# Start-up rework of the DLRM tower kernel: dummy matmuls on the TensorEngine, paced loads of the interaction kernel and weights, and a new pair layout for the "second" slots

A Trainium2 kernel in raw Bass, reviewed for correctness before it was run.

## The reference

~~~python
import numpy as np
import jax
import jax.numpy as jnp
def _softmax(x, axis=-1):
    return jax.nn.softmax(x, axis=axis)
def _gelu(x):
    return jax.nn.gelu(x, approximate=True)
def _silu(x):
    return jax.nn.silu(x)
def _sigmoid(x):
    return jax.nn.sigmoid(x)
def _layernorm(x, axis=-1, eps=1e-05):
    m = jnp.mean(x, axis=axis, keepdims=True)
    v = jnp.var(x, axis=axis, keepdims=True)
    return (x - m) / jnp.sqrt(v + eps)
def _scatter_add(tgt, idx, src, axis=0):
    return tgt.at[idx].add(src)
def _segment_sum(src, seg, n):
    return jax.ops.segment_sum(src, seg, n)
kernel_name = 'mk_dlrm_tower_d1_rec_r8_17b2c2'
def setup_inputs(seed: int=0):
    np.random.seed(seed)
    _w = jnp.asarray
    def _rec_inputs():
        import jax
        import jax.numpy as jnp
        _tk = jax.random.key(seed)
        dense_ctx = jax.random.normal(jax.random.fold_in(_tk, 190), (2048, 16), jnp.float32)
        ids = jnp.stack([jax.random.randint(jax.random.fold_in(_tk, 200 + f), (2048,), 0, v, jnp.int32) for f, v in enumerate([1000, 125000, 12500, 1250, 12500, 125000, 1000, 12500, 125000, 1000, 1000, 1250, 12500, 12500, 1250, 1000, 1250, 12500, 1250, 12500, 1000, 1000, 1000, 12500, 1250, 1250, 1250, 1000, 1250, 1000, 1000, 1000])], axis=1)
        tbl_0 = 0.05 * jax.random.normal(jax.random.fold_in(_tk, 500 + 0), (1000, 64), jnp.float32)
        tbl_1 = 0.05 * jax.random.normal(jax.random.fold_in(_tk, 500 + 1), (125000, 64), jnp.float32)
        tbl_2 = 0.05 * jax.random.normal(jax.random.fold_in(_tk, 500 + 2), (12500, 64), jnp.float32)
        tbl_3 = 0.05 * jax.random.normal(jax.random.fold_in(_tk, 500 + 3), (1250, 64), jnp.float32)
        tbl_4 = 0.05 * jax.random.normal(jax.random.fold_in(_tk, 500 + 4), (12500, 64), jnp.float32)
        tbl_5 = 0.05 * jax.random.normal(jax.random.fold_in(_tk, 500 + 5), (125000, 64), jnp.float32)
        tbl_6 = 0.05 * jax.random.normal(jax.random.fold_in(_tk, 500 + 6), (1000, 64), jnp.float32)
        tbl_7 = 0.05 * jax.random.normal(jax.random.fold_in(_tk, 500 + 7), (12500, 64), jnp.float32)
        tbl_8 = 0.05 * jax.random.normal(jax.random.fold_in(_tk, 500 + 8), (125000, 64), jnp.float32)
        tbl_9 = 0.05 * jax.random.normal(jax.random.fold_in(_tk, 500 + 9), (1000, 64), jnp.float32)
        tbl_10 = 0.05 * jax.random.normal(jax.random.fold_in(_tk, 500 + 10), (1000, 64), jnp.float32)
        tbl_11 = 0.05 * jax.random.normal(jax.random.fold_in(_tk, 500 + 11), (1250, 64), jnp.float32)
        tbl_12 = 0.05 * jax.random.normal(jax.random.fold_in(_tk, 500 + 12), (12500, 64), jnp.float32)
        tbl_13 = 0.05 * jax.random.normal(jax.random.fold_in(_tk, 500 + 13), (12500, 64), jnp.float32)
        tbl_14 = 0.05 * jax.random.normal(jax.random.fold_in(_tk, 500 + 14), (1250, 64), jnp.float32)
        tbl_15 = 0.05 * jax.random.normal(jax.random.fold_in(_tk, 500 + 15), (1000, 64), jnp.float32)
        tbl_16 = 0.05 * jax.random.normal(jax.random.fold_in(_tk, 500 + 16), (1250, 64), jnp.float32)
        tbl_17 = 0.05 * jax.random.normal(jax.random.fold_in(_tk, 500 + 17), (12500, 64), jnp.float32)
        tbl_18 = 0.05 * jax.random.normal(jax.random.fold_in(_tk, 500 + 18), (1250, 64), jnp.float32)
        tbl_19 = 0.05 * jax.random.normal(jax.random.fold_in(_tk, 500 + 19), (12500, 64), jnp.float32)
        tbl_20 = 0.05 * jax.random.normal(jax.random.fold_in(_tk, 500 + 20), (1000, 64), jnp.float32)
        tbl_21 = 0.05 * jax.random.normal(jax.random.fold_in(_tk, 500 + 21), (1000, 64), jnp.float32)
        tbl_22 = 0.05 * jax.random.normal(jax.random.fold_in(_tk, 500 + 22), (1000, 64), jnp.float32)
        tbl_23 = 0.05 * jax.random.normal(jax.random.fold_in(_tk, 500 + 23), (12500, 64), jnp.float32)
        tbl_24 = 0.05 * jax.random.normal(jax.random.fold_in(_tk, 500 + 24), (1250, 64), jnp.float32)
        tbl_25 = 0.05 * jax.random.normal(jax.random.fold_in(_tk, 500 + 25), (1250, 64), jnp.float32)
        tbl_26 = 0.05 * jax.random.normal(jax.random.fold_in(_tk, 500 + 26), (1250, 64), jnp.float32)
        tbl_27 = 0.05 * jax.random.normal(jax.random.fold_in(_tk, 500 + 27), (1000, 64), jnp.float32)
        tbl_28 = 0.05 * jax.random.normal(jax.random.fold_in(_tk, 500 + 28), (1250, 64), jnp.float32)
        tbl_29 = 0.05 * jax.random.normal(jax.random.fold_in(_tk, 500 + 29), (1000, 64), jnp.float32)
        tbl_30 = 0.05 * jax.random.normal(jax.random.fold_in(_tk, 500 + 30), (1000, 64), jnp.float32)
        tbl_31 = 0.05 * jax.random.normal(jax.random.fold_in(_tk, 500 + 31), (1000, 64), jnp.float32)
        _rk = jax.random.fold_in(_tk, 7)
        W_top1 = 0.0441942 * jax.random.normal(jax.random.fold_in(_tk, 801), (512, 512), jnp.float32)
        W_top2 = 0.0441942 * jax.random.normal(jax.random.fold_in(_tk, 802), (512, 256), jnp.float32)
        W_top3 = 0.0625 * jax.random.normal(jax.random.fold_in(_tk, 803), (256, 1), jnp.float32)
        b_top1 = jnp.zeros((512,), jnp.float32)
        b_top2 = jnp.zeros((256,), jnp.float32)
        return (dense_ctx, ids, tbl_0, tbl_1, tbl_2, tbl_3, tbl_4, tbl_5, tbl_6, tbl_7, tbl_8, tbl_9, tbl_10, tbl_11, tbl_12, tbl_13, tbl_14, tbl_15, tbl_16, tbl_17, tbl_18, tbl_19, tbl_20, tbl_21, tbl_22, tbl_23, tbl_24, tbl_25, tbl_26, tbl_27, tbl_28, tbl_29, tbl_30, tbl_31, W_top1, b_top1, W_top2, b_top2, W_top3)
    dense_ctx, ids, tbl_0, tbl_1, tbl_2, tbl_3, tbl_4, tbl_5, tbl_6, tbl_7, tbl_8, tbl_9, tbl_10, tbl_11, tbl_12, tbl_13, tbl_14, tbl_15, tbl_16, tbl_17, tbl_18, tbl_19, tbl_20, tbl_21, tbl_22, tbl_23, tbl_24, tbl_25, tbl_26, tbl_27, tbl_28, tbl_29, tbl_30, tbl_31, W_top1, b_top1, W_top2, b_top2, W_top3 = _rec_inputs()
    def _L0_rec_setup():
        import jax, jax.numpy as jnp
        import numpy as np
        B = 256
        NUM_FIELDS = 32
        EMBED = 64
        P = NUM_FIELDS * (NUM_FIELDS - 1) // 2
        _ROW, _COL = np.triu_indices(NUM_FIELDS, k=1)
        ROW_IDX = jnp.asarray(_ROW, dtype=jnp.int32)
        COL_IDX = jnp.asarray(_COL, dtype=jnp.int32)
        key = jax.random.key(seed)
        k1, k2 = jax.random.split(key)
        emb_inputs = jax.random.normal(k1, (B, NUM_FIELDS, EMBED), dtype=jnp.float32)
        fan_in = P * EMBED
        fan_out = EMBED
        std = float(np.sqrt(2.0 / (fan_in + fan_out)))
        kernel = jax.random.normal(k2, (EMBED, P, EMBED), dtype=jnp.float32) * std
        return {'emb_inputs': emb_inputs, 'kernel': kernel}
    _L0_rec_all = _L0_rec_setup()
    _L0_rec_in = {k: v for k, v in _L0_rec_all.items() if k in ('kernel',)}
    del _L0_rec_all
    return {'dense_ctx': dense_ctx, 'ids': ids, 'tbl_0': tbl_0, 'tbl_1': tbl_1, 'tbl_2': tbl_2, 'tbl_3': tbl_3, 'tbl_4': tbl_4, 'tbl_5': tbl_5, 'tbl_6': tbl_6, 'tbl_7': tbl_7, 'tbl_8': tbl_8, 'tbl_9': tbl_9, 'tbl_10': tbl_10, 'tbl_11': tbl_11, 'tbl_12': tbl_12, 'tbl_13': tbl_13, 'tbl_14': tbl_14, 'tbl_15': tbl_15, 'tbl_16': tbl_16, 'tbl_17': tbl_17, 'tbl_18': tbl_18, 'tbl_19': tbl_19, 'tbl_20': tbl_20, 'tbl_21': tbl_21, 'tbl_22': tbl_22, 'tbl_23': tbl_23, 'tbl_24': tbl_24, 'tbl_25': tbl_25, 'tbl_26': tbl_26, 'tbl_27': tbl_27, 'tbl_28': tbl_28, 'tbl_29': tbl_29, 'tbl_30': tbl_30, 'tbl_31': tbl_31, 'W_top1': W_top1, 'b_top1': b_top1, 'W_top2': W_top2, 'b_top2': b_top2, 'W_top3': W_top3, 'L0_rec_kernel': _L0_rec_in['kernel']}
def reference(dense_ctx, ids, tbl_0, tbl_1, tbl_2, tbl_3, tbl_4, tbl_5, tbl_6, tbl_7, tbl_8, tbl_9, tbl_10, tbl_11, tbl_12, tbl_13, tbl_14, tbl_15, tbl_16, tbl_17, tbl_18, tbl_19, tbl_20, tbl_21, tbl_22, tbl_23, tbl_24, tbl_25, tbl_26, tbl_27, tbl_28, tbl_29, tbl_30, tbl_31, W_top1, b_top1, W_top2, b_top2, W_top3, L0_rec_kernel):
    import jax
    import jax.numpy as jnp
    def _L0_rec_ref(emb_inputs, kernel):
        import jax, jax.numpy as jnp
        import numpy as np
        B = 256
        NUM_FIELDS = 32
        EMBED = 64
        P = NUM_FIELDS * (NUM_FIELDS - 1) // 2
        _ROW, _COL = np.triu_indices(NUM_FIELDS, k=1)
        ROW_IDX = jnp.asarray(_ROW, dtype=jnp.int32)
        COL_IDX = jnp.asarray(_COL, dtype=jnp.int32)
        p = emb_inputs[:, ROW_IDX]
        q = emb_inputs[:, COL_IDX]
        return jnp.einsum('bne,hne,bnh->bn', p, kernel, q)
    e = jnp.stack([tbl_0[ids[:, 0]], tbl_1[ids[:, 1]], tbl_2[ids[:, 2]], tbl_3[ids[:, 3]], tbl_4[ids[:, 4]], tbl_5[ids[:, 5]], tbl_6[ids[:, 6]], tbl_7[ids[:, 7]], tbl_8[ids[:, 8]], tbl_9[ids[:, 9]], tbl_10[ids[:, 10]], tbl_11[ids[:, 11]], tbl_12[ids[:, 12]], tbl_13[ids[:, 13]], tbl_14[ids[:, 14]], tbl_15[ids[:, 15]], tbl_16[ids[:, 16]], tbl_17[ids[:, 17]], tbl_18[ids[:, 18]], tbl_19[ids[:, 19]], tbl_20[ids[:, 20]], tbl_21[ids[:, 21]], tbl_22[ids[:, 22]], tbl_23[ids[:, 23]], tbl_24[ids[:, 24]], tbl_25[ids[:, 25]], tbl_26[ids[:, 26]], tbl_27[ids[:, 27]], tbl_28[ids[:, 28]], tbl_29[ids[:, 29]], tbl_30[ids[:, 30]], tbl_31[ids[:, 31]]], axis=1)
    z = _L0_rec_ref(e, L0_rec_kernel)
    z = z.reshape(z.shape[0], -1)
    h = jnp.concatenate([z, dense_ctx], axis=1)
    h = jnp.maximum(h @ W_top1 + b_top1, 0.0)
    h = jnp.maximum(h @ W_top2 + b_top2, 0.0)
    y = h @ W_top3
    return y
_drawn_inputs = setup_inputs
def setup_inputs(seed=0):
    import zlib
    import numpy as np
    out = dict(_drawn_inputs(seed))
    spreads = {'b_top1': (0.0, 0.1), 'b_top2': (0.0, 0.1)}
    factors = {'tbl_0': 8.0,
     'tbl_1': 8.0,
     'tbl_2': 8.0,
     'tbl_3': 8.0,
     'tbl_4': 8.0,
     'tbl_5': 8.0,
     'tbl_6': 8.0,
     'tbl_7': 8.0,
     'tbl_8': 8.0,
     'tbl_9': 8.0,
     'tbl_10': 8.0,
     'tbl_11': 8.0,
     'tbl_12': 8.0,
     'tbl_13': 8.0,
     'tbl_14': 8.0,
     'tbl_15': 8.0,
     'tbl_16': 8.0,
     'tbl_17': 8.0,
     'tbl_18': 8.0,
     'tbl_19': 8.0,
     'tbl_20': 8.0,
     'tbl_21': 8.0,
     'tbl_22': 8.0,
     'tbl_23': 8.0,
     'tbl_24': 8.0,
     'tbl_25': 8.0,
     'tbl_26': 8.0,
     'tbl_27': 8.0,
     'tbl_28': 8.0,
     'tbl_29': 8.0,
     'tbl_30': 8.0,
     'tbl_31': 8.0,
     'L0_rec_kernel': 8.0}
    for name, (base, spread) in spreads.items():
        noise = np.random.default_rng([zlib.crc32(name.encode()), seed]).standard_normal(out[name].shape)
        drawn = base * np.exp(spread * noise) if base else spread * noise
        out[name] = jnp.asarray(drawn.astype(out[name].dtype))
    for name, factor in factors.items():
        out[name] = (out[name] * factor).astype(out[name].dtype)
    return out
~~~

## The kernel before

This version passed the check below.

~~~python
from contextlib import ExitStack
import concourse.bass as bass
from concourse import mybir
ALU = mybir.AluOpType
ACT = mybir.ActivationFunctionType
AX_X = mybir.AxisListType.X
F32 = mybir.dt.float32
I32 = mybir.dt.int32
U32 = mybir.dt.uint32
P = 128
BANK = 512
GF = 8
GS = GF // 2
T_RING = 3
SHARED_RING = 6
TURNED_RING = 8
BURST = 4
SUM_LAG = (5, 6, 6, 8)
LAST_SUM_LAG = 3
REDUCE_LAG = (2, 2, 3, 2, 4, 1, 2, 1)
QUAD = 32
ORDER = ("first second",
         "cross0 turned0 turned0 cross0 first second",
         "turned0 turned1 cross0 turned1 cross0 turned1 turned0 turned1 first second",
         "cross0 turned1 turned2 cross0 cross1 turned2 turned0 turned1 turned2 turned0 cross1 turned2 first second")
PAUSE_AFTER = 4
EVAC_LEAD_0 = 3
EVAC_LEAD = 1
LAYER_LEAD = 0
DVE_SHARE = {"cross": 6, "first": 7, "second": 7}
LAST_SHARE = {30: 11, 31: 7}
K_LEAD = 3
TR_STEP = (-2, 0, 0, 16)
Z_STEP = 7
MLP_STEP = {("l1", 0): (1, 10), ("l1", 1): (1, 22), ("l1", 2): (1, 26), ("l1", 3): (2, 6),
            ("l2", 0): (2, 10), ("l2", 1): (2, 22), ("l3", 0): (2, 25)}
LAST_PAIR_STEP = {("l1", 0): (1, 9), ("l1", 1): (1, 17), ("l1", 2): (1, 23), ("l1", 3): (2, 1),
                  ("l2", 0): (2, 2), ("l2", 1): (2, 6), ("l3", 0): (2, 9)}
LAST_STEP = {("l1", 0): (1, 13), ("l1", 1): (1, 14), ("l1", 2): (1, 19), ("l1", 3): (1, 20),
             ("l2", 0): (1, 22), ("l2", 1): (1, 25), ("l3", 0): (1, 27)}
def plan(fields):
    slots = []
    for h in range(fields // GF):
        f = [GF * h + x for x in range(GF)]
        n = 0
        for word in ORDER[h].split():
            if word[:-1] in ("cross", "turned"):
                kind, g, a = word[:-1], int(word[-1]), n // h
                new, old = f[2 * a:2 * a + 2], [GF * g + x for x in range(GF)]
                n += 1
                if kind == "cross":
                    slots.append(((kind, g, h, a), [[(new[x], j) for j in old] for x in (0, 1)]))
                else:
                    slots.append(((kind, g, h, a), [[(i, j) for i in old[x::2] for j in new] for x in (0, 1)]))
            elif word == "first":
                slots.append(((word, h, h, GS - 1), [[(i, j) for i in (f[x], f[x + 2]) for j in f[4:8]] for x in (0, 1)]))
            else:
                slots.append(((word, h, h, GS - 1),
                              [[(f[i + 4 * k], f[j + 4 * k]) for k in (0, 1) for i, j in ((2, 1), (0, 2), (0, 3))],
                               [(f[i + 4 * k], f[j + 4 * k]) for k in (0, 1) for i, j in ((1, 0), (3, 1), (3, 2))]]))
    return slots
def bank_of(kind, x):
    return 1 - x if kind == "second" else x
def placed(kind, halves):
    return halves[1] + halves[0] if kind == "second" else halves[0] + halves[1]
def runs(pairs):
    out = []
    for m, (i, _) in enumerate(pairs):
        if out and out[-1][0] == i:
            out[-1][2] += 1
        else:
            out.append([i, m, 1])
    return out
def z_columns(slots):
    at, k, columns = 0, 0, []
    for (kind, *_), halves in slots:
        n = len(halves[0]) + len(halves[1])
        if kind == "turned":
            columns.append([2 * P + q % 2 * P + q // 2 * QUAD + 2 * k + j for q in range(n // 2) for j in (0, 1)])
            k += 1
        else:
            columns.append(list(range(at, at + n)))
            at += n
    return columns, list(range(at, 2 * P))
def dlrm_tower(nc, dense, ids, tables, W1, b1, W2, b2, W3, KT, out):
    B, DC = dense.shape
    NF = len(tables)
    D = tables[0].shape[1]
    H1, H2 = W2.shape
    TILES = B // P
    NP = NF * (NF - 1) // 2
    GROUPS = NF // GF
    KC = W1.shape[0] // P
    M1, M2 = H1 // P, H2 // P
    SLOTS = plan(NF)
    NS = len(SLOTS)
    SIZE = [len(halves[0]) + len(halves[1]) for _, halves in SLOTS]
    K_AT = [sum(SIZE[:s]) for s in range(NS)]
    UPRIGHT = [s for s in range(NS) if SLOTS[s][0][0] != "turned"]
    TURNED = [s for s in range(NS) if SLOTS[s][0][0] == "turned"]
    Z_COLUMNS, DENSE_AT = z_columns(SLOTS)
    ZB = KC - 2
    assert sum(SIZE) == NP and NP + DC == KC * P and KC == 4 and 2 * D == P and TILES % 2 == 0
    assert sorted(sum(Z_COLUMNS, DENSE_AT)) == list(range(KC * P))
    assert 2 * len(TURNED) == QUAD and len(TURNED) % BURST == 0 and len(UPRIGHT) % 2 == 0 and SHARED_RING % 2 == 0
    FIRST_BLOCK = 1 + max(n for n, s in enumerate(UPRIGHT) if Z_COLUMNS[s][0] < P)
    STEPS = TILES * NS
    first_right = [min(s for s, (k, _) in enumerate(SLOTS) if k[2] == g) for g in range(GROUPS)]
    first_own = [min(s for s, (k, _) in enumerate(SLOTS) if k[1] == k[2] == g) for g in range(GROUPS)]
    pairs = [{(min(x), max(x)) for half in halves for x in half} for _, halves in SLOTS]
    assert len(set().union(*pairs)) == NP
    last_right = [max(s for s, (k, _) in enumerate(SLOTS) if k[2] == g) for g in range(GROUPS)]
    MLPS = [(x, x + 1) for x in range(0, TILES - 2, 2)] + [(TILES - 2,), (TILES - 1,)]
    MLP_OF = {t: x for x, tiles in enumerate(MLPS) for t in tiles}
    REDUCES = [[tuple(UPRIGHT[n:n + 2]) for n in range(0, len(UPRIGHT), 2)] for t in range(TILES)]
    REDUCES[-1][-1:] = [(s,) for s in UPRIGHT[-2:]]
    reduces_by = {}
    for t in range(TILES):
        for n, some in enumerate(REDUCES[t]):
            lag = REDUCE_LAG[n] if t < TILES - 1 else 1
            reduces_by.setdefault(NS * t + some[-1] + lag, []).append((t, some))
    def reduces_of(n):
        t, n = divmod(n, len(UPRIGHT))
        return sum(map(len, REDUCES[:t])) + sum(UPRIGHT.index(some[0]) < n for some in (REDUCES[t] if t < TILES else []))
    upright_at = {(t, s): len(UPRIGHT) * t + n for t in range(TILES) for n, s in enumerate(UPRIGHT)}
    turned_at = {(t, s): len(TURNED) * t + n for t in range(TILES) for n, s in enumerate(TURNED)}
    bursts = len(TURNED) // BURST
    burst_at = {NS * t + TURNED[BURST * n + BURST - 1] + (LAST_SUM_LAG if t == TILES - 1 else SUM_LAG[n]): (t, n)
                for t in range(TILES) for n in range(bursts)}
    assert len(burst_at) == TILES * bursts
    evac_at = {NS * t + TURNED[-1] + SUM_LAG[-1]: t for t in range(TILES - 1)}
    STACKS = GROUPS * GS
    UNITS = [[range(0, GS), *(range(x, x + 1) for x in range(GS, STACKS))]]
    UNITS += [[range(GS * g, GS * g + GS) for g in range(GROUPS)]] * (TILES - 1)
    def unit_of(t, stack):
        return next(n for n, unit in enumerate(UNITS[t]) if stack in unit)
    turns = []
    for n, unit in enumerate(UNITS[0]):
        g, a = unit[0] // GS, unit[0] % GS
        turns.append((first_right[g] + g * a - 1, "tr", 0, n))
    for t in range(1, TILES):
        for g in range(GROUPS):
            turns.append((NS * t + TR_STEP[g], "tr", t, g))
    for t in range(TILES - 1):
        turns.append((NS * (t + 1) + Z_STEP, "z", t, 0))
    for x, tiles in enumerate(MLPS[:-1]):
        for (what, m), at in (LAST_STEP if len(tiles) == 1 else LAST_PAIR_STEP if tiles[-1] == TILES - 3 else MLP_STEP).items():
            turns.append((NS * (tiles[-1] + at[0]) + at[1], what, x, m))
    turns.sort(key=lambda x: x[0])
    turn_at = {use[1:]: n for n, use in enumerate(turns)}
    for x, tiles in enumerate(MLPS[:-1]):
        order = [turn_at["z", t, 0] for t in tiles] + [turn_at["l1", x, m] for m in range(M1)]
        order += [turn_at["l2", x, m] for m in range(M2)] + [turn_at["l3", x, 0]]
        assert order == sorted(order) and (x == 0 or turn_at["l2", x - 1, M2 - 1] < turn_at["l1", x, 0])
    layers = [n for n, (_, what, *_) in enumerate(turns) if what not in ("tr", "z")]
    assert all(later[0] > turns[n][0] for n in layers for later in turns[n + 1:n + 2])
    turns_by = {}
    for n, (at, *use) in enumerate(turns):
        turns_by.setdefault(at, []).append((n, *use))
    ring = []
    for at in range(-1, STEPS):
        if at >= 0:
            ring.append(at)
        ring += [-1 - n for n, use in enumerate(turns) if use[0] == at]
    place_in_ring = {x: n for n, x in enumerate(ring)}
    assert len(ring) == STEPS + len(turns) and ring[-3:] == [STEPS - 3, STEPS - 2, STEPS - 1]
    ctx = ExitStack()
    with ctx:
        def sb(name, shape, dt):
            return ctx.enter_context(nc.sbuf_tensor(name, shape, dt))
        def sem(name):
            return ctx.enter_context(nc.semaphore(name))
        kst = sb("kst", [P, NP * D // 2], F32)
        E = sb("E", [P, 2, NF, D], F32)
        eT = sb("eT", [P, 2, NF // 2, P], F32)
        prod = sb("prod", [P, SHARED_RING, 2 * BANK], F32)
        prod_t = sb("prod_t", [P, TURNED_RING, 2 * BANK], F32)
        z = sb("z", [P, 2, ZB * P], F32)
        zT = sb("zT", [P, 2, KC, 2 * P], F32)
        h1T = sb("h1T", [P, M1, 2 * P], F32)
        h2T = sb("h2T", [P, M2, 2 * P], F32)
        w1 = sb("w1", [P, KC, H1], F32)
        w2 = sb("w2", [P, M1, H2], F32)
        w3 = sb("w3", [P, M2], F32)
        b1c = sb("b1c", [P, M1], F32)
        b2c = sb("b2c", [P, M2], F32)
        ident = sb("ident", [P, P], F32)
        ones = sb("ones", [P, 2 * QUAD - 2], F32)
        idx = sb("idx", [P, TILES, NF], I32)
        y = sb("y", [1, 2, 2 * P], F32)
        pause = sb("pause", [P, BANK], F32)
        T = ctx.enter_context(nc.psum_tensor("T", [P, T_RING, 2 * BANK], F32))
        psZ = ctx.enter_context(nc.psum_tensor("psZ", [P, 2, BANK], F32))
        idx_first = sem("idx_first")
        idx_rest = sem("idx_rest")
        gathered_0 = [sem(f"gathered_0_{x}") for x in range(STACKS)]
        gathered = [[sem(f"gathered{u}_{g}") for g in range(GROUPS)] for u in range(2)]
        dense_in = [sem(f"dense_in{u}") for u in range(2)]
        weights_in = sem("weights_in")
        k_in = [sem(f"k_in{s}") for s in range(NS)]
        ident_0 = sem("ident_0")
        ident_1 = sem("ident_1")
        ones_0 = sem("ones_0")
        ones_1 = sem("ones_1")
        paused = sem("paused")
        turn_done = sem("turn_done")
        turn_out = sem("turn_out")
        half_done = sem("half_done")
        t_ready = sem("t_ready")
        mult_done = sem("mult_done")
        dve_reduced = sem("dve_reduced")
        act_reduced = sem("act_reduced")
        summed = sem("summed")
        z_block_out = sem("z_block_out")
        tail_pe = sem("tail_pe")
        tail_act = sem("tail_act")
        tail_dve = sem("tail_dve")
        y_out = [sem(f"y_out{u}") for u in range(2)]
        def share(t, s):
            return LAST_SHARE.get(s, DVE_SHARE[SLOTS[s][0][0]]) if t == TILES - 1 else DVE_SHARE[SLOTS[s][0][0]]
        ends = [T[:, x % T_RING, BANK * y:BANK * y + P] for x in range(len(ring) - 3, len(ring)) for y in (0, 1)]
        Z_OUT, L1_OUT = (ends[0], ends[4]), (psZ[:, TILES % 2, 0:P], ends[1], ends[2], ends[3])
        L2_OUT, L3_OUT = (ends[5], psZ[:, (TILES - 1) % 2, 0:P]), ends[0]
        LAST_ZT = (len(MLPS) - 1) % 2
        def k_cols(s):
            return slice(K_AT[s] * D // 2, (K_AT[s] + SIZE[s]) * D // 2)
        def place(t, s):
            return prod[:, upright_at[t, s] % SHARED_RING, :]
        def place_turned(t, s):
            return prod_t[:, turned_at[t, s] % TURNED_RING, :]
        def s_ring(t, s):
            return place_in_ring[NS * t + s] % T_RING
        def two_banks(n):
            return T[:, place_in_ring[-1 - n] % T_RING, :].rearrange("p (x c) -> p x c", x=2)
        block = ctx.enter_context(nc.Block())
        @block.sync
        def _(sp):
            def load_k(s):
                sp.dma_start(kst[:, k_cols(s)], KT[:, k_cols(s)]).then_inc(k_in[s], 16)
            def load_dense(t):
                to = z[:, t % 2, DENSE_AT[0]:DENSE_AT[0] + DC]
                sp.dma_start(to, dense[bass.ts(t, P), :]).then_inc(dense_in[t % 2], 16)
            def store_y(x):
                start, size = MLPS[x][0] * P, len(MLPS[x]) * P
                sp.dma_start(out[:, start:start + size], y[:, x % 2, 0:size]).then_inc(y_out[x % 2], 16)
            sp.dma_start(idx[:, 0, :], ids[0:P, :]).then_inc(idx_first, 16)
            for s in range(NS):
                stack = GS * SLOTS[s][0][2] + SLOTS[s][0][3] - K_LEAD
                if SLOTS[s][0][2] > 0 and (stack < 0 or SLOTS[s][0][2:] != SLOTS[s - 1][0][2:]):
                    sp.wait_ge(gathered_0[max(0, stack)], 16 * 2)
                load_k(s)
                if s == first_own[1]:
                    sp.dma_start(idx[:, 1:TILES, :], ids[P:B, :].rearrange("(t p) f -> p t f", p=P)).then_inc(idx_rest, 16)
            load_dense(0)
            load_dense(1)
            sp.wait_ge(gathered_0[STACKS - 1], 16 * 2)
            sp.dma_start(w1[:, :, :], W1.rearrange("(k p) m -> p k m", p=P)).then_inc(weights_in, 16)
            sp.dma_start(w2[:, :, :], W2.rearrange("(k p) m -> p k m", p=P)).then_inc(weights_in, 16)
            sp.dma_start(w3[:, :], W3).then_inc(weights_in, 16)
            sp.dma_start(b1c[:, :], b1).then_inc(weights_in, 16)
            sp.dma_start(b2c[:, :], b2).then_inc(weights_in, 16)
            for t in range(TILES):
                if t >= 1 and t + 1 < TILES:
                    sp.wait_ge(turn_done, turn_at["z", t - 1, 0] + 1)
                    load_dense(t + 1)
                for x, tiles in enumerate(MLPS[:-1]):
                    if NS * t <= turns[turn_at["l3", x, 0]][0] < NS * (t + 1):
                        sp.wait_ge(turn_out, turn_at["l3", x, 0] + 1)
                        store_y(x)
            sp.wait_ge(tail_act, 6)
            store_y(len(MLPS) - 1)
            for u in range(2):
                sp.wait_ge(y_out[u], 16 * len(MLPS[u::2]))
        @block.gpsimd
        def _(pool):
            def gather(t, f):
                u, g = t % 2, f // GF
                if t == 0 and f == 0:
                    pool.wait_ge(idx_first, 16)
                if t == 1 and f == 0:
                    pool.wait_ge(idx_rest, 16)
                if t >= 1 and NS * (t - 1) + f > 0:
                    pool.wait_ge(mult_done, NS * (t - 1) + f)
                nc.gpsimd.indirect_dma_start(
                    out=E[:, u, f, :], out_offset=None, in_=tables[f],
                    in_offset=bass.IndirectOffsetOnAxis(ap=idx[:, t, f:f + 1].bitcast(U32), axis=0),
                ).then_inc(gathered[u][g] if t else gathered_0[f // 2], 16)
            def keep_apart(n):
                if n > 0:
                    pool.wait_ge(paused, n)
                nc.gpsimd.memset(pause[:, :], 0.0).then_inc(paused, 1)
            nc.gpsimd.memset(ident[:, :], 0.0).then_inc(ident_0, 1)
            for f in range(GF):
                gather(0, f)
                if f % PAUSE_AFTER == PAUSE_AFTER - 1:
                    keep_apart(f // PAUSE_AFTER)
            pool.wait_ge(ident_0, 1)
            nc.gpsimd.affine_select(out=ident[:, :], in_=ident[:, :], compare_op=ALU.not_equal, fill=1.0,
                                    base=0, pattern=[[-1, P]], channel_multiplier=1).then_inc(ident_1, 1)
            for f in range(GF, NF):
                gather(0, f)
                if f % PAUSE_AFTER == PAUSE_AFTER - 1:
                    keep_apart(f // PAUSE_AFTER)
            for t in range(1, TILES):
                for f in range(NF):
                    gather(t, f)
        @block.scalar
        def _(act):
            def empty(n, what, t, m):
                act.wait_ge(turn_done, n + 1)
                if what in ("tr", "z"):
                    if what == "tr":
                        unit = UNITS[t][m]
                        blocks, to = len(unit), eT[:, t % 2, unit[0]:unit[-1] + 1, :]
                    else:
                        at = MLPS[MLP_OF[t]].index(t) * P
                        blocks, to = ZB, zT[:, MLP_OF[t] % 2, 0:ZB, at:at + P]
                    last = nc.scalar.activation(to.rearrange("p k (x b) -> p x k b", b=D),
                                                two_banks(n)[:, :, 0:blocks * D].rearrange("p x (k b) -> p x k b", b=D), ACT.Copy)
                else:
                    x, size = t, len(MLPS[t]) * P
                    source = two_banks(n)[:, :, 0:size // 2]
                    def halves(o):
                        return o.rearrange("p (x b) -> p x b", x=2)
                    if what == "l1":
                        last = nc.scalar.activation(halves(h1T[:, m, 0:size]), source, ACT.Relu, bias=b1c[:, m:m + 1])
                    elif what == "l2":
                        last = nc.scalar.activation(halves(h2T[:, m, 0:size]), source, ACT.Relu, bias=b2c[:, m:m + 1])
                    else:
                        if x >= 2:
                            act.wait_ge(y_out[x % 2], 16 * (x // 2))
                        last = nc.scalar.activation(halves(y[:, x % 2, 0:size]), source[0:1], ACT.Copy)
                last.then_inc(turn_out, 1)
            def evacuate_block(t):
                at = MLPS[MLP_OF[t]].index(t) * P
                act.wait_ge(summed, bursts * (t + 1))
                nc.scalar.activation(zT[:, MLP_OF[t] % 2, ZB:KC, at:at + P], psZ[:, t % 2, 0:2 * P].rearrange("p (k b) -> p k b", b=P), ACT.Copy).then_inc(z_block_out, 1)
            def reduce(t, s):
                act.wait_ge(mult_done, NS * t + s + 1)
                if s == UPRIGHT[0] and t >= 2:
                    act.wait_ge(turn_done, turn_at["z", t - 2, 0] + 1)
                for m in range(share(t, s), SIZE[s]):
                    x = place(t, s)[:, m * D:(m + 1) * D]
                    last = nc.scalar.activation(x, x, ACT.Copy, accum_out=z[:, t % 2, Z_COLUMNS[s][m]:Z_COLUMNS[s][m] + 1])
                last.then_inc(act_reduced, 1)
            empty_by, step = {}, -1
            for n, (at, *use) in enumerate(turns):
                step = max(step, at - (EVAC_LEAD_0 if at < NS else LAYER_LEAD if n in layers else EVAC_LEAD))
                empty_by.setdefault(step, []).append((n, *use))
            first_layer = True
            for n, *use in empty_by.get(-1, []):
                empty(n, *use)
            for t in range(TILES):
                for s in range(NS):
                    if NS * t + s in evac_at:
                        evacuate_block(evac_at[NS * t + s])
                    for n, what, x, m in empty_by.get(NS * t + s, []):
                        if what == "l1" and first_layer:
                            act.wait_ge(weights_in, 5 * 16)
                            first_layer = False
                        empty(n, what, x, m)
                    if (t, s) in upright_at:
                        reduce(t, s)
                    if (t, s) == (TILES - 1, NS - 3):
                        act.wait_ge(tail_pe, 1)
                        nc.scalar.activation(zT[:, LAST_ZT, 0, 0:P], Z_OUT[0], ACT.Copy).then_inc(tail_act, 1)
                        evacuate_block(TILES - 1)
            act.wait_ge(tail_pe, 2)
            nc.scalar.activation(zT[:, LAST_ZT, 1, 0:P], Z_OUT[1], ACT.Copy).then_inc(tail_act, 1)
            for m in (0, 2):
                act.wait_ge(tail_pe, 3 + m)
                nc.scalar.activation(h1T[:, m, 0:P], L1_OUT[m], ACT.Relu, bias=b1c[:, m:m + 1]).then_inc(tail_act, 1)
            act.wait_ge(tail_pe, 3 + M1)
            nc.scalar.activation(h2T[:, 0, 0:P], L2_OUT[0], ACT.Relu, bias=b2c[:, 0:1]).then_inc(tail_act, 1)
            act.wait_ge(tail_pe, 3 + M1 + M2)
            act.wait_ge(y_out[LAST_ZT], 16 * ((len(MLPS) - 1) // 2))
            nc.scalar.activation(y[:, LAST_ZT, 0:P], L3_OUT[0:1], ACT.Copy).then_inc(tail_act, 1)
        @block.vector
        def _(dve):
            def multiply(t, s):
                (kind, g, h, a), _ = SLOTS[s]
                u = t % 2
                dve.wait_ge(t_ready, NS * t + s + 1)
                if kind == "turned":
                    if t == 0 or s == first_right[h] or SLOTS[s - 1][0][0] != "turned":
                        dve.wait_ge(turn_out, turn_at["tr", t, unit_of(t, GS * h + a)] + 1)
                    n = turned_at[t, s] - TURNED_RING
                    if n >= 0:
                        dve.wait_ge(summed, n // BURST + 1)
                    j = (GF * h) // 2 + a
                    nc.vector.tensor_tensor(place_turned(t, s).rearrange("p (q b) -> p q b", b=P),
                                            T[:, s_ring(t, s), :].rearrange("p (q b) -> p q b", b=P),
                                            eT[:, u, j:j + 1, :].broadcast_to([P, 2 * GS, P]), ALU.mult).then_inc(mult_done, 1)
                    return
                if s == first_own[h]:
                    if t == 0:
                        for x in range(GS * h, GS * h + GS):
                            dve.wait_ge(gathered_0[x], 16 * 2)
                    else:
                        dve.wait_ge(gathered[u][h], 16 * GF * ((t + 1) // 2))
                before = upright_at[t, s] - SHARED_RING + 1
                if before > 0:
                    dve.wait_ge(act_reduced, before)
                    dve.wait_ge(dve_reduced, reduces_of(before))
                p = place(t, s)[:, 0:SIZE[s] * D].rearrange("p (x m h) -> p x m h", x=2, h=D)
                ts = T[:, s_ring(t, s), :].rearrange("p (x m h) -> p x m h", x=2, h=D)
                right = E[:, u, GF * g:GF * g + GF, :]
                if kind == "cross":
                    last = nc.vector.tensor_tensor(p, ts, right.unsqueeze(1).broadcast_to([P, 2, GF, D]), ALU.mult)
                elif kind == "first":
                    rights = right[:, 4:8, :].rearrange("p f h -> p (f h)").unsqueeze(1).broadcast_to([P, 4, 4 * D])
                    last = nc.vector.tensor_tensor(place(t, s).rearrange("p (k m) -> p k m", k=4),
                                                   T[:, s_ring(t, s), :].rearrange("p (k m) -> p k m", k=4), rights, ALU.mult)
                else:
                    rights = bass.AP(right.tensor, right.offset, [list(right.ap[0]), [D, 2], [4 * D, 2], [1, 3 * D]])
                    last = nc.vector.tensor_tensor(p.rearrange("p x (k m) h -> p x k (m h)", k=2),
                                                   ts[:, :, 0:6, :].rearrange("p x (k m) h -> p x k (m h)", k=2), rights, ALU.mult)
                last.then_inc(mult_done, 1)
            def reduce(t, some):
                k, at = share(t, some[0]), Z_COLUMNS[some[0]][0]
                by = Z_COLUMNS[some[-1]][0] - at if len(some) > 1 else P
                for n, s in enumerate(some):
                    assert share(t, s) == k and Z_COLUMNS[s][:k] == list(range(at + n * by, at + n * by + k))
                dve.wait_ge(mult_done, NS * t + some[-1] + 1)
                ring = upright_at[t, some[0]] % SHARED_RING
                p = prod[:, ring:ring + len(some), 0:k * D].rearrange("p x (n h) -> p x n h", h=D)
                to = z[:, t % 2, at:at + k]
                nc.vector.tensor_reduce(bass.AP(to.tensor, to.offset, [list(to.ap[0]), [by, len(some)], [1, k]]), p, AX_X, ALU.add).then_inc(dve_reduced, 1)
            nc.vector.memset(ones[:, :], 0.0).then_inc(ones_0, 1)
            dve.wait_ge(ones_0, 1)
            for x in (0, 1):
                nc.vector.memset(ones[x * D:x * D + D, QUAD - 2 + x:QUAD - 1 + x], 1.0).then_inc(ones_1, 1)
            for at in range(STEPS + 1):
                t, s = at // NS, at % NS
                if at < STEPS:
                    multiply(t, s)
                    if s == UPRIGHT[0] and t >= 2:
                        dve.wait_ge(turn_done, turn_at["z", t - 2, 0] + 1)
                for t, some in reduces_by.get(at, []):
                    reduce(t, some)
            def relu(o, x, bias):
                nc.vector.tensor_scalar(o, x, bias, 0.0, ALU.add, ALU.max).then_inc(tail_dve, 1)
            for m in (1, 3):
                dve.wait_ge(tail_pe, 3 + m)
                relu(h1T[:, m, 0:P], L1_OUT[m], b1c[:, m:m + 1])
            dve.wait_ge(tail_pe, 4 + M1)
            relu(h2T[:, 1, 0:P], L2_OUT[1], b2c[:, 1:2])
        @block.tensor
        def _(pe):
            def free_place(at):
                if at >= T_RING:
                    x = ring[at - T_RING]
                    if x >= 0:
                        pe.wait_ge(mult_done, x + 1)
                    else:
                        pe.wait_ge(turn_out, -x)
            def transpose_rows(o, source):
                for x in (0, 1):
                    rows = slice(x * D, x * D + D)
                    last = nc.tensor.matmul(o[:, x, :], source[rows], ident[rows, rows], is_transpose=True, start=True, stop=True)
                return last
            def use_turn(n, what, t, m):
                at = place_in_ring[-1 - n]
                free_place(at)
                banks = two_banks(n)
                if what == "tr":
                    if t > 0:
                        pe.wait_ge(gathered[t % 2][m], 16 * GF * ((t + 1) // 2))
                    for k, x in enumerate(UNITS[t][m]):
                        if t == 0:
                            pe.wait_ge(gathered_0[x], 16 * 2)
                        last = transpose_rows(banks[:, :, k * D:(k + 1) * D], E[:, t % 2, 2 * x:2 * x + 2, :].rearrange("p f h -> p (f h)"))
                elif what == "z":
                    pe.wait_ge(dve_reduced, reduces_of(len(UPRIGHT) * (t + 1)))
                    pe.wait_ge(act_reduced, len(UPRIGHT) * (t + 1))
                    pe.wait_ge(dense_in[t % 2], 16 * (t // 2 + 1))
                    for k in range(ZB):
                        last = transpose_rows(banks[:, :, k * D:(k + 1) * D], z[:, t % 2, k * P:(k + 1) * P])
                else:
                    wait_inputs(what, t, m)
                    dense_half(n, what, t, m, 0).then_inc(half_done, 1)
                    return
                last.then_inc(turn_done, 1)
            def change_over(n, what, x, m):
                pe.wait_ge(half_done, layers.index(n) + 1)
                dense_half(n, what, x, m, 1).then_inc(turn_done, 1)
            def layer(part, banks, half, w, source, blocks):
                for k in range(blocks):
                    for x in (0, 1):
                        rows, to = slice(x * D, x * D + D), x ^ part
                        last = nc.tensor.matmul(banks[:, to, 0:half], w(k)[rows], source(k)[rows, to * half:(to + 1) * half],
                                                start=(part == 0 and k == 0), stop=(part == 1 and k == blocks - 1))
                return last
            def dense_half(n, what, x, m, part):
                banks, half = two_banks(n), len(MLPS[x]) * P // 2
                if what == "l1":
                    return layer(part, banks, half, lambda k: w1[:, k, m * P:(m + 1) * P], lambda k: zT[:, x % 2, k, :], KC)
                if what == "l2":
                    return layer(part, banks, half, lambda k: w2[:, k, m * P:(m + 1) * P], lambda k: h1T[:, k, :], M1)
                return layer(part, banks[0:1], half, lambda k: w3[:, k:k + 1], lambda k: h2T[:, k, :], M2)
            def wait_inputs(what, x, m):
                if what == "l1" and m == 0:
                    if x == 0:
                        pe.wait_ge(weights_in, 5 * 16)
                    pe.wait_ge(z_block_out, MLPS[x][-1] + 1)
                    pe.wait_ge(turn_out, turn_at["z", MLPS[x][-1], 0] + 1)
                elif m == 0:
                    pe.wait_ge(turn_out, turn_at[("l1", x, M1 - 1) if what == "l2" else ("l2", x, M2 - 1)] + 1)
            def products(t, s):
                (kind, g, h, a), halves = SLOTS[s]
                if t == 0:
                    pe.wait_ge(k_in[s], 16)
                if t == 0 or s == first_right[h]:
                    pe.wait_ge(turn_out, turn_at["tr", t, unit_of(t, GS * h + a)] + 1)
                free_place(place_in_ring[NS * t + s])
                at = K_AT[s] * D // 2
                if kind == "turned":
                    for m in range(GS):
                        for x in (0, 1):
                            rows = slice(x * D, x * D + D)
                            last = nc.tensor.matmul(T[:, s_ring(t, s), x * BANK + m * P:x * BANK + (m + 1) * P],
                                                    kst[rows, at + m * P:at + (m + 1) * P], eT[rows, t % 2, GS * g + m, :],
                                                    start=True, stop=True)
                    last.then_inc(t_ready, 1)
                    return
                parts = [runs(half) for half in halves]
                order = [(x, *part) for both in zip(*parts) for x, part in enumerate(both)]
                order += [(x, *part) for x in (0, 1) for part in parts[x][min(map(len, parts)):]]
                for x, i, m, w in order:
                    rows = slice(x * D, x * D + D)
                    assert i % 2 == x
                    bank = bank_of(kind, x) * BANK
                    last = nc.tensor.matmul(T[:, s_ring(t, s), bank + m * D:bank + (m + w) * D],
                                            eT[rows, t % 2, i // 2, :], kst[rows, at + m * D:at + (m + w) * D], start=True, stop=True)
                last.then_inc(t_ready, 1)
            def sum_burst(t, n):
                pe.wait_ge(mult_done, NS * t + TURNED[BURST * n + BURST - 1] + 1)
                if n == 0 and t == 0:
                    pe.wait_ge(ones_1, 2)
                if n == 0 and t > 1:
                    pe.wait_ge(z_block_out, t - 1)
                for k in range(BURST * n, BURST * n + BURST):
                    p = place_turned(t, TURNED[k])
                    for c in range(P // QUAD):
                        last = nc.tensor.matmul(psZ[c * QUAD:(c + 1) * QUAD, t % 2, 0:2 * P], ones[:, QUAD - 2 - 2 * k:2 * QUAD - 2 - 2 * k],
                                                p[:, 2 * c * P:(2 * c + 2) * P], start=(k == 0), stop=(k == len(TURNED) - 1))
                last.then_inc(summed, 1)
            pe.wait_ge(ident_1, 1)
            for n, *use in turns_by.get(-1, []):
                use_turn(n, *use)
            for at in range(STEPS):
                products(at // NS, at % NS)
                for n, what, *use in turns_by.get(at - 1, []):
                    if n in layers:
                        change_over(n, what, *use)
                for n, *use in turns_by.get(at, []):
                    use_turn(n, *use)
                if at in burst_at and at < STEPS - 1:
                    sum_burst(*burst_at[at])
            def transpose_last(k, slots):
                pe.wait_ge(dve_reduced, reduces_of(len(UPRIGHT) * (TILES - 1) + slots))
                pe.wait_ge(act_reduced, len(UPRIGHT) * (TILES - 1) + slots)
                nc.tensor.transpose(Z_OUT[k], z[:, (TILES - 1) % 2, k * P:(k + 1) * P], ident[:, :]).then_inc(tail_pe, 1)
            def last_l1(m, k):
                return nc.tensor.matmul(L1_OUT[m], w1[:, k, m * P:(m + 1) * P], zT[:, LAST_ZT, k, 0:P], start=(k == 2), stop=(k == 1))
            pe.wait_ge(mult_done, STEPS - 2)
            transpose_last(0, FIRST_BLOCK)
            for at in range(STEPS - 1, STEPS + LAST_SUM_LAG):
                if at in burst_at:
                    sum_burst(*burst_at[at])
            pe.wait_ge(turn_out, len(turns))
            pe.wait_ge(z_block_out, TILES)
            pe.wait_ge(dense_in[(TILES - 1) % 2], 16 * ((TILES - 1) // 2 + 1))
            for m in range(M1):
                if m == 2:
                    pe.wait_ge(mult_done, STEPS - 1)
                for k in (2, 3):
                    last_l1(m, k)
            pe.wait_ge(tail_act, 1)
            for m in range(M1):
                last_l1(m, 0)
            pe.wait_ge(mult_done, STEPS)
            transpose_last(1, len(UPRIGHT))
            pe.wait_ge(tail_act, 2)
            for m in range(M1):
                last_l1(m, 1).then_inc(tail_pe, 1)
            for k in range(M1):
                if k % 2:
                    pe.wait_ge(tail_dve, k // 2 + 1)
                else:
                    pe.wait_ge(tail_act, 3 + k // 2)
                for m in range(M2):
                    last = nc.tensor.matmul(L2_OUT[m], w2[:, k, m * P:(m + 1) * P], h1T[:, k, 0:P], start=(k == 0), stop=(k == M1 - 1))
                    if k == M1 - 1:
                        last.then_inc(tail_pe, 1)
            for k in range(M2):
                if k:
                    pe.wait_ge(tail_dve, 3)
                else:
                    pe.wait_ge(tail_act, 5)
                last = nc.tensor.matmul(L3_OUT[0:1], w3[:, k:k + 1], h2T[:, k, 0:P], start=(k == 0), stop=(k == M2 - 1))
            last.then_inc(tail_pe, 1)
def kernel(**inputs):
    import numpy as np
    import concourse.bacc as bacc
    from concourse.bass_utils import run_bass_kernel_spmd
    nc = bacc.Bacc("TRN2", target_bir_lowering=False, num_devices=1)
    arrays = {}
    def given(name, a):
        a = np.ascontiguousarray(a)
        arrays[name] = a
        return nc.dram_tensor(name, a.shape, mybir.dt.from_np(a.dtype), kind="ExternalInput").ap()
    fields = inputs["ids"].shape[1]
    args = [given(n, inputs[n]) for n in ("dense_ctx", "ids")]
    args.append([given(f"tbl_{f}", inputs[f"tbl_{f}"]) for f in range(fields)])
    def number(i, j):
        i, j = min(i, j), max(i, j)
        return i * (fields - 1) - i * (i - 1) // 2 + j - i - 1
    slots = plan(fields)
    W1 = np.asarray(inputs["W_top1"])
    pairs = W1.shape[0] - inputs["dense_ctx"].shape[1]
    columns, dense_at = z_columns(slots)
    W1z = np.empty_like(W1)
    for s, ((kind, *_), halves) in enumerate(slots):
        W1z[columns[s]] = W1[[number(i, j) for i, j in placed(kind, halves)]]
    W1z[dense_at] = W1[pairs:]
    args += [given("W_top1", W1z), given("b_top1", np.asarray(inputs["b_top1"]).reshape(-1, P).T),
             given("W_top2", inputs["W_top2"]), given("b_top2", np.asarray(inputs["b_top2"]).reshape(-1, P).T),
             given("W_top3", np.asarray(inputs["W_top3"]).reshape(-1, P).T)]
    k = np.asarray(inputs["L0_rec_kernel"])
    rows = [np.concatenate([k[:, number(i, j), :].T if i < j else k[:, number(i, j), :]
                            for _, halves in slots for i, j in halves[x]], axis=1) for x in (0, 1)]
    args.append(given("K_T", np.concatenate(rows, axis=0)))
    batch = inputs["ids"].shape[0]
    out = nc.dram_tensor("y_out_dram", (1, batch), F32, kind="ExternalOutput").ap()
    dlrm_tower(nc, *args, out)
    r = run_bass_kernel_spmd(nc, [arrays], core_ids=[0])
    return r.results[0]["y_out_dram"].reshape(batch, 1)
~~~

## The change

The change aims to shorten the start of the kernel. Dummy matmuls on zeroed memory keep the TensorEngine busy while it waits for the first gathers, and more fill the gaps of steps 1 to 4. Loads of the interaction kernel are held to `K_AHEAD` slots ahead of the products, and the top-layer weights come after the first tile's products, so that early gathers get the DMA engines. The "second" slots get a pair order in which both operand halves sit in their natural PSUM bank, with the multiply done as two vector instructions.

~~~diff
--- before.py
+++ after.py
@@ -23,14 +23,16 @@
          "cross0 turned0 turned0 cross0 first second",
          "turned0 turned1 cross0 turned1 cross0 turned1 turned0 turned1 first second",
          "cross0 turned1 turned2 cross0 cross1 turned2 turned0 turned1 turned2 turned0 cross1 turned2 first second")
 PAUSE_AFTER = 4
+WARM_UP = {-1: 22, 1: 1, 2: 1, 3: 1, 4: 1}
 EVAC_LEAD_0 = 3
 EVAC_LEAD = 1
 LAYER_LEAD = 0
 DVE_SHARE = {"cross": 6, "first": 7, "second": 7}
 LAST_SHARE = {30: 11, 31: 7}
 K_LEAD = 3
+K_AHEAD = 10
 TR_STEP = (-2, 0, 0, 16)
 Z_STEP = 7
 MLP_STEP = {("l1", 0): (1, 10), ("l1", 1): (1, 22), ("l1", 2): (1, 26), ("l1", 3): (2, 6),
             ("l2", 0): (2, 10), ("l2", 1): (2, 22), ("l3", 0): (2, 25)}
@@ -55,15 +57,11 @@
             elif word == "first":
                 slots.append(((word, h, h, GS - 1), [[(i, j) for i in (f[x], f[x + 2]) for j in f[4:8]] for x in (0, 1)]))
             else:
                 slots.append(((word, h, h, GS - 1),
-                              [[(f[i + 4 * k], f[j + 4 * k]) for k in (0, 1) for i, j in ((2, 1), (0, 2), (0, 3))],
-                               [(f[i + 4 * k], f[j + 4 * k]) for k in (0, 1) for i, j in ((1, 0), (3, 1), (3, 2))]]))
+                              [[(f[i], f[j]) for i, j in ((2, 0), (2, 1), (4, 5), (4, 6), (0, 1), (0, 3))],
+                               [(f[i], f[j]) for i, j in ((3, 1), (3, 2), (5, 6), (5, 7), (7, 4), (7, 6))]]))
     return slots
-def bank_of(kind, x):
-    return 1 - x if kind == "second" else x
-def placed(kind, halves):
-    return halves[1] + halves[0] if kind == "second" else halves[0] + halves[1]
 def runs(pairs):
     out = []
     for m, (i, _) in enumerate(pairs):
         if out and out[-1][0] == i:
@@ -200,8 +198,9 @@
         k_in = [sem(f"k_in{s}") for s in range(NS)]
         ident_0 = sem("ident_0")
         ident_1 = sem("ident_1")
         ones_0 = sem("ones_0")
+        zeros_0 = sem("zeros_0")
         ones_1 = sem("ones_1")
         paused = sem("paused")
         turn_done = sem("turn_done")
         turn_out = sem("turn_out")
@@ -247,14 +246,16 @@
             for s in range(NS):
                 stack = GS * SLOTS[s][0][2] + SLOTS[s][0][3] - K_LEAD
                 if SLOTS[s][0][2] > 0 and (stack < 0 or SLOTS[s][0][2:] != SLOTS[s - 1][0][2:]):
                     sp.wait_ge(gathered_0[max(0, stack)], 16 * 2)
+                if s > K_AHEAD:
+                    sp.wait_ge(t_ready, s - K_AHEAD)
                 load_k(s)
                 if s == first_own[1]:
                     sp.dma_start(idx[:, 1:TILES, :], ids[P:B, :].rearrange("(t p) f -> p t f", p=P)).then_inc(idx_rest, 16)
-            load_dense(0)
-            load_dense(1)
-            sp.wait_ge(gathered_0[STACKS - 1], 16 * 2)
+                    load_dense(0)
+                    load_dense(1)
+            sp.wait_ge(t_ready, NS)
             sp.dma_start(w1[:, :, :], W1.rearrange("(k p) m -> p k m", p=P)).then_inc(weights_in, 16)
             sp.dma_start(w2[:, :, :], W2.rearrange("(k p) m -> p k m", p=P)).then_inc(weights_in, 16)
             sp.dma_start(w3[:, :], W3).then_inc(weights_in, 16)
             sp.dma_start(b1c[:, :], b1).then_inc(weights_in, 16)
@@ -411,11 +412,14 @@
                     rights = right[:, 4:8, :].rearrange("p f h -> p (f h)").unsqueeze(1).broadcast_to([P, 4, 4 * D])
                     last = nc.vector.tensor_tensor(place(t, s).rearrange("p (k m) -> p k m", k=4),
                                                    T[:, s_ring(t, s), :].rearrange("p (k m) -> p k m", k=4), rights, ALU.mult)
                 else:
-                    rights = bass.AP(right.tensor, right.offset, [list(right.ap[0]), [D, 2], [4 * D, 2], [1, 3 * D]])
-                    last = nc.vector.tensor_tensor(p.rearrange("p x (k m) h -> p x k (m h)", k=2),
-                                                   ts[:, :, 0:6, :].rearrange("p x (k m) h -> p x k (m h)", k=2), rights, ALU.mult)
+                    def rights(f, *steps):
+                        return bass.AP(right.tensor, right.offset + f * D, [list(right.ap[0]), *map(list, steps)])
+                    nc.vector.tensor_tensor(p[:, :, 0:4, :].rearrange("p x (k m) h -> p x k (m h)", k=2),
+                                            ts[:, :, 0:4, :].rearrange("p x (k m) h -> p x k (m h)", k=2),
+                                            rights(0, (D, 2), (5 * D, 2), (1, 2 * D)), ALU.mult)
+                    last = nc.vector.tensor_tensor(p[:, :, 4:6, :], ts[:, :, 4:6, :], rights(1, (3 * D, 2), (2 * D, 2), (1, D)), ALU.mult)
                 last.then_inc(mult_done, 1)
             def reduce(t, some):
                 k, at = share(t, some[0]), Z_COLUMNS[some[0]][0]
                 by = Z_COLUMNS[some[-1]][0] - at if len(some) > 1 else P
@@ -425,8 +429,9 @@
                 ring = upright_at[t, some[0]] % SHARED_RING
                 p = prod[:, ring:ring + len(some), 0:k * D].rearrange("p x (n h) -> p x n h", h=D)
                 to = z[:, t % 2, at:at + k]
                 nc.vector.tensor_reduce(bass.AP(to.tensor, to.offset, [list(to.ap[0]), [by, len(some)], [1, k]]), p, AX_X, ALU.add).then_inc(dve_reduced, 1)
+            nc.vector.memset(prod_t[:, 0, 0:BANK], 0.0).then_inc(zeros_0, 1)
             nc.vector.memset(ones[:, :], 0.0).then_inc(ones_0, 1)
             dve.wait_ge(ones_0, 1)
             for x in (0, 1):
                 nc.vector.memset(ones[x * D:x * D + D, QUAD - 2 + x:QUAD - 1 + x], 1.0).then_inc(ones_1, 1)
@@ -528,9 +533,9 @@
                 order += [(x, *part) for x in (0, 1) for part in parts[x][min(map(len, parts)):]]
                 for x, i, m, w in order:
                     rows = slice(x * D, x * D + D)
                     assert i % 2 == x
-                    bank = bank_of(kind, x) * BANK
+                    bank = x * BANK
                     last = nc.tensor.matmul(T[:, s_ring(t, s), bank + m * D:bank + (m + w) * D],
                                             eT[rows, t % 2, i // 2, :], kst[rows, at + m * D:at + (m + w) * D], start=True, stop=True)
                 last.then_inc(t_ready, 1)
             def sum_burst(t, n):
@@ -544,13 +549,19 @@
                     for c in range(P // QUAD):
                         last = nc.tensor.matmul(psZ[c * QUAD:(c + 1) * QUAD, t % 2, 0:2 * P], ones[:, QUAD - 2 - 2 * k:2 * QUAD - 2 - 2 * k],
                                                 p[:, 2 * c * P:(2 * c + 2) * P], start=(k == 0), stop=(k == len(TURNED) - 1))
                 last.then_inc(summed, 1)
+            def warm_up(n):
+                for _ in range(n):
+                    nc.tensor.matmul(psZ[:, 0, 0:2 * P], prod_t[:, 0, 0:P], prod_t[:, 0, P:3 * P], start=True, stop=True)
+            pe.wait_ge(zeros_0, 1)
+            warm_up(WARM_UP[-1])
             pe.wait_ge(ident_1, 1)
             for n, *use in turns_by.get(-1, []):
                 use_turn(n, *use)
             for at in range(STEPS):
                 products(at // NS, at % NS)
+                warm_up(WARM_UP.get(at, 0))
                 for n, what, *use in turns_by.get(at - 1, []):
                     if n in layers:
                         change_over(n, what, *use)
                 for n, *use in turns_by.get(at, []):
@@ -620,10 +631,10 @@
     W1 = np.asarray(inputs["W_top1"])
     pairs = W1.shape[0] - inputs["dense_ctx"].shape[1]
     columns, dense_at = z_columns(slots)
     W1z = np.empty_like(W1)
-    for s, ((kind, *_), halves) in enumerate(slots):
-        W1z[columns[s]] = W1[[number(i, j) for i, j in placed(kind, halves)]]
+    for s, (_, halves) in enumerate(slots):
+        W1z[columns[s]] = W1[[number(i, j) for half in halves for i, j in half]]
     W1z[dense_at] = W1[pairs:]
     args += [given("W_top1", W1z), given("b_top1", np.asarray(inputs["b_top1"]).reshape(-1, P).T),
              given("W_top2", inputs["W_top2"]), given("b_top2", np.asarray(inputs["b_top2"]).reshape(-1, P).T),
              given("W_top3", np.asarray(inputs["W_top3"]).reshape(-1, P).T)]
~~~

## The check

The check is the build for the chip, then a run in the instruction-level simulator with its race detector on. The run must end, and the outputs must be finite and agree with the reference within bounds. The ways it can end:

A. it passes
B. a data race: two accesses to the same memory (SBUF, PSUM or DRAM) that nothing orders, a PSUM bank conflict among them
C. a semaphore race: a wait that different increments can meet, or an increment or clear that is not ordered with a wait and can change what the wait sees
D. deadlock or hang: instructions wait on each other for ever, whether the build finds the cycle, the simulator stops, or the run times out
E. NaN or inf turns up in an output or on the way
F. wrong values: finite, but they differ from the reference by more than the check allows
G. a read of memory that was never written or still holds another tile's data, or an access out of bounds
H. the build refuses the kernel: no space, an operand or instruction that the hardware rules do not allow, or a check of the builder such as low-precision accumulation
I. the chip stops the program with an error

## The review, before the run

**Pair layout.** With fields numbered inside a group, `first` covers {0..3}×{4..7}. The new `second` lists cover 02, 12, 01, 03, 13, 23 and 45, 46, 56, 57, 47, 67. That is all twelve remaining pairs, once each. Left fields are even in half 0 and odd in half 1, so `assert i % 2 == x` holds.

- The first multiply uses `rights(0, (D, 2), (5 * D, 2), (1, 2 * D))`. It gives fields 0,1 and 5,6 for x=0, and 1,2 and 6,7 for x=1, matching columns 0..3 of each half.
- The second uses `rights(1, (3 * D, 2), (2 * D, 2), (1, D))`. It gives 1,3 and 4,6, matching columns 4 and 5.
- `W1z` now takes half 0 then half 1. This is the order of `prod` now that the bank is `x * BANK`. `K_T` was already in that order. Safe.
- Each operand has three free dimensions, as before. Only the second multiply increments `mult_done`. The first precedes it on the same in-order engine and writes disjoint columns.

**Loads.** `load_k(s)` waits for `t_ready >= s - 10`, which needs only kernel slots up to s-11, all already issued. `wait_ge(t_ready, NS)` needs no weight, since the first `l1` turn comes in tile 2. The dense loads write columns that no reduction writes. No cycle is visible.

**Semaphores.** `zeros_0` gets one increment and one wait. `t_ready` is incremented by the TensorEngine alone, in order.

**Warm-up output.** `psZ[:, 0, 0:2 * P]` is written by the TensorEngine only, before `sum_burst(0, 0)`. That burst opens with `start=(k == 0)` in all four quadrants. By the Trainium skill's PSUM page, such a matmul clears the written-bits and overwrites, so dummy results cannot leak in. ScalarE reads the bank only after `summed`.

**Warm-up input, the least trusted place.** `warm_up` reads `prod_t[:, 0, 0:P]` and `prod_t[:, 0, P:3 * P]`, which is part of entry 0 of the ring of turned products.

`ORDER` gives slots 0 first, 1 second, 2 cross, 3 turned, 4 turned. Slot 3 therefore has `turned_at` 0, and `multiply(0, 3)` writes all 1024 columns of `prod_t[:, 0, :]`.

`WARM_UP` has entries at steps 3 and 4, and the call stands after `products(at // NS, at % NS)`. VectorE's waits before the slot 3 write are:

- `t_ready >= 4`, met by the last product matmul of slot 3, which precedes the step 3 warm-up;
- `turn_out >= 3`, for stack 5, whose turn ran at step 2;
- no `summed` wait, because `n = 0 - 8` is negative.

None of these covers the step 3 dummy matmul. It carries no increment and is issued after the `t_ready` increment. VectorE may write entry 0 while that matmul reads it.

The step 4 warm-up is also unordered, in the other direction. The ring runs t0, s0, s1, t1, s2, t2, s3, t3, s4, t4. `free_place(8)` for slot 4 waits for t2's `turn_out`. `free_place(7)` for t3 waits for `mult_done >= 3`, which is slot 2. The first wait for slot 3's multiply, `mult_done >= 4`, is in `free_place(9)` for t4, and that follows the step 4 warm-up.

The 22 initial dummies and those at steps 1 and 2 are safe. They precede slot 3's products, and the tensor engine page of the Trainium skill says matmuls complete in program order. The zeroing memset is ordered before `multiply(0, 3)` through `zeros_0` and then `t_ready`.

Numbers would stay right, because the dummy sums are overwritten and the operands are finite. The fault is the unordered SBUF access itself, which a race detector is there to report.

Chances: A 7%, B 87%, C 1%, D 1%, E 1%, F 1%, G 1%, H 1%, I 0%.

Forecast: B

## The result

The version failed with a data race.

~~~text
RaceCondition: Single-core race (core 0)
WRITE(prod_t) without proper synchronization with prior op READ(prod_t) which is PE instruction #57, but this WRITE is only synchronized with PE instructions through #56.
Prior Instruction I-7394 :  PE Matmult out=[dt.float32@psZ_set:[[1024, 128], [1, 256]]] in=[dt.float32@prod_t_set+128:[[8192, 128], [1, 256]], dt.float32@prod_t_set:[[8192, 128], [1, 128]]] start_tensor_calc=True stop_tensor_calc=True tile_size=(128, 128) tile_position=(0, 0) 
Current Instruction I-5018 : DVE TensorTensor wait:S[turn_out]>=3 out=[dt.float32@prod_t_set:[[8192, 128], [1, 1024]]] in=[dt.float32@T_set:[[3072, 128], [1, 1024]], dt.float32@eT_set+640:[[4096, 128], [0, 8], [1, 128]]] op=AluOpType.mult  update:S[mult_done]++1
~~~

## The repair

A later version passed the same check. Against the failing version:

~~~diff
--- before.py
+++ after.py
@@ -430,7 +430,7 @@
                 p = prod[:, ring:ring + len(some), 0:k * D].rearrange("p x (n h) -> p x n h", h=D)
                 to = z[:, t % 2, at:at + k]
                 nc.vector.tensor_reduce(bass.AP(to.tensor, to.offset, [list(to.ap[0]), [by, len(some)], [1, k]]), p, AX_X, ALU.add).then_inc(dve_reduced, 1)
-            nc.vector.memset(prod_t[:, 0, 0:BANK], 0.0).then_inc(zeros_0, 1)
+            nc.vector.memset(prod_t[:, TURNED_RING - 1, 0:BANK], 0.0).then_inc(zeros_0, 1)
             nc.vector.memset(ones[:, :], 0.0).then_inc(ones_0, 1)
             dve.wait_ge(ones_0, 1)
             for x in (0, 1):
@@ -552,7 +552,7 @@
                 last.then_inc(summed, 1)
             def warm_up(n):
                 for _ in range(n):
-                    nc.tensor.matmul(psZ[:, 0, 0:2 * P], prod_t[:, 0, 0:P], prod_t[:, 0, P:3 * P], start=True, stop=True)
+                    nc.tensor.matmul(psZ[:, 0, 0:2 * P], prod_t[:, TURNED_RING - 1, 0:P], prod_t[:, TURNED_RING - 1, P:3 * P], start=True, stop=True)
             pe.wait_ge(zeros_0, 1)
             warm_up(WARM_UP[-1])
             pe.wait_ge(ident_1, 1)
~~~

## Which parts matter

Each of these was run through the same check:

- only the part of the repair at lines 433 to 433 (from `nc.vector.memset(prod_t[:, 0, 0:BANK], 0.0).then_inc(zeros_0, 1)`) of the failing version: read memory that it had not written, or went out of bounds ("RuntimeError: Attempt to read data for sbuf tensor prod_t (id: 10) accessed memory that's uninitialized")
- only the part of the repair at lines 555 to 555 (from `nc.tensor.matmul(psZ[:, 0, 0:2 * P], prod_t[:, 0, 0:P], prod_t[:, 0, P`) of the failing version: read memory that it had not written, or went out of bounds ("RuntimeError: Attempt to read data for sbuf tensor prod_t (id: 10) accessed memory that's uninitialized")

## Why

**The fault.** The dummy matmuls and the turned products share entry 0 of `prod_t`. `warm_up` reads it through `prod_t[:, 0, 0:P]` and `prod_t[:, 0, P:3 * P]`. `place_turned` gives the same entry to the first turned slot. `ORDER` makes slot 3 the first turned slot, so `multiply(0, 3)` on VectorE writes all 1024 columns of it.

**The tool's write.** The write's second operand is `eT_set+640`, which is 5 × 128. That is stack 5 of tile 0, the new fields of slot 3 (`h` = 1, `a` = 1). Its wait `S[turn_out]>=3` is turn 2, the turn of that stack. The instruction is therefore `multiply(0, 3)`.

**The tool's read.** Counting TensorEngine matmuls in code order:

- 22 initial dummies: 22
- turn at step -1, four stacks of two: 30
- slot 0, four runs: 34
- slot 1, six runs: 40; its dummy: 41; turn of stack 4: 43
- slot 2, two runs: 45; its dummy: 46; turn of stack 5: 48
- slot 3, eight matmuls: 56; its dummy: 57

This agrees with the message if its numbers count matmuls. Number 56 is the last product of slot 3, which carries the `t_ready` increment. Number 57 is the dummy of step 3, issued after it.

**Why nothing orders the two.** `multiply(0, 3)` waits for `t_ready >= 4`, which covers the TensorEngine through 56. The wait on `turn_out` reaches back to an earlier turn. `summed` is not waited for, since `n = 0 - 8` is negative. Number 57 carries no increment at all, so VectorE may overwrite entry 0 while it is being read.

By the code, the dummy of step 4 has the same fault. The first TensorEngine wait for `mult_done >= 4` is in `free_place(9)`, which comes after that dummy. The simulator stopped at the step 3 pair, so no run shows this second race.

**The repair.** Both changed lines move the zeroed source to entry `TURNED_RING - 1`, which is 7. The turned slots begin 3, 4, 8, 9, 11, 13, 14, 15, so, after the memset, entry 7 is first written by `multiply(0, 15)`. That write waits for `t_ready >= 16`. Its increment is on the last product of slot 15, after every dummy in TensorEngine order, the last dummy being at step 4. The dummies now all lie behind a semaphore that VectorE already waits for, so this is a cure and not a silenced check.

The runs of parts show that the two lines belong together. With the memset line alone, the matmuls still read entry 0, which nothing has written by then. With the matmul line alone, they read entry 7, which is likewise unwritten. Both runs stopped on uninitialised memory in `prod_t`.

**Unrelated lines.** The new pair layout, the two-part multiply, `K_AHEAD`, the moved dense loads and `bank = x * BANK` are all unchanged in the version that passed.

**What is not settled.** No run shows the step 4 race on its own, or the effect of dropping only the entries 3 and 4 from `WARM_UP`.

## On a chip

Probably no wrong result: the dummy's output goes to `psZ[:, 0, 0:2 * P]`, which `sum_burst(0, 0)` reopens with `start=(k == 0)` before ScalarE reads it, and by the Trainium skill's PSUM page such a matmul overwrites what was there. By the code, the race changes only what the dummies of steps 3 and 4 read: zeros, products or a mix of them. This rests on the code and that page; no chip run is shown.

## The review in hindsight

The forecast was right, and the cause was the one the tool reported. The deciding step was to ask which slot first writes entry 0 of `prod_t`, and then to list every wait in front of that write. The review found slot 3, `t_ready >= 4` and `turn_out >= 3`, and noted that the dummy "carries no increment and is issued after the `t_ready` increment". The tool's wait `S[turn_out]>=3` and its "only synchronized with PE instructions through #56" match this.

The review also separated the safe dummies (the initial 22 and those of steps 1 and 2) from the unsafe ones by their place relative to slot 3's products. Its second race, at step 4, follows from the ring positions it wrote out, but the run stopped before it could confirm it. Apart from the source entry of the dummies and their memset, which the repair moved, the parts of the change that it called safe are unchanged in the version that passed.

## What to carry to other kernels

When filler work borrows a live buffer as its source, find the first real writer of that buffer and check that its wait covers the last filler read, not just the first. An instruction issued after the one that carries the semaphore increment is not covered by a wait on that increment, even on the same in-order engine. Borrowing the ring entry that is written last gave that margin here without a new semaphore, and the initialising write had to move together with the reads.
